# A change to a kernel

A Trainium2 kernel in raw Bass. Each change is traced through the code before it is run; then its result is given, and at the end why.

## The inputs

From the reference program:

~~~python
kernel_name = 'mk_gnn_preln_d2_gnn_r64_13ce04'
~~~

The reference program's inputs, by name, type and shape:

~~~text
x: float32 [50000, 256]
src: int32 [12500]
dst: int32 [12500]
edge_attr_64: float32 [12500, 64]
edge_weight: float32 [12500]
L0_gnn_weight: float32 [256, 256]
L1_gnn_Wq: float32 [256, 256]
L1_gnn_Wk: float32 [256, 256]
L1_gnn_Wv: float32 [256, 256]
L1_gnn_W1: float32 [64, 256]
L1_gnn_b1: float32 [256]
L1_gnn_W2: float32 [256, 8]
L1_gnn_b2: float32 [8]
L1_gnn_Wo: float32 [256, 256]
L1_gnn_bo: float32 [256]
~~~

## The kernel

This version passes the check below. Parts that the changes do not touch are left out, as marked.

~~~python
import concourse.bass as bass
import numpy as np
from concourse import mybir
from contextlib import ExitStack
N, E, D, H, FE = 50000, 12500, 256, 8, 64
HD = D // H
P = 128
J = 7
T = -(-E // P)
G = T // J
EP = T * P
GE = J * P
NC = D // P
GH = G * H
EPS = 1e-5
BIG = 1e30
PAD_DST = 65535
SKIP = 1000000.0
BR = 9
IDLE = (10, 4, 16, 5, 12, 3)
NROW = N // P
BULK = NROW // BR
REST = NROW - BULK * BR
TAIL = N - NROW * P
EARLY = G
LAG = J + 4
LAST_Q = T - LAG - 1
MIDDLE = EARLY + 24
PARTS = ((0, 4), (4, J))
EVEN, ODD = (J + 1) // 2, J // 2
HALVES = ((0, EVEN * P), (EVEN * P, GE))
QUARTERS = (0, 2 * P, 4 * P, GE - 2 * P)
def gnn_program(nc, x, dst, src, wgt, eattr, W, Wq, Wk, Wv, W1, b1, W2, b2, Wo, bo, out):
    f32 = mybir.dt.float32
    i32 = mybir.dt.int32
    bf16 = mybir.dt.bfloat16
    u16 = mybir.dt.uint16
    ALU = mybir.AluOpType
    ACT = mybir.ActivationFunctionType
    AX = mybir.AxisListType.X
    x1_d = nc.dram_tensor("x1", (EP, D), f32, kind="Internal").ap()
    h2_d = nc.dram_tensor("h2", (EP, D), f32, kind="Internal").ap()
    q_d = nc.dram_tensor("q", (EP, D), f32, kind="Internal").ap()
    srcf_d = nc.dram_tensor("src_f", (T, P), u16, kind="Internal").ap()
    end_d = nc.dram_tensor("run_end", (EP,), bf16, kind="Internal").ap()
    cont_d = nc.dram_tensor("cont", (EP + 1,), bf16, kind="Internal").ap()
    ctx = ExitStack()
    with ctx:
        def sb(name, shape, dt=f32):
            return ctx.enter_context(nc.sbuf_tensor(name, shape, dt))
        def pb(name, shape, dt=f32):
            return ctx.enter_context(nc.psum_tensor(name, shape, dt))
        def sem(name):
            return ctx.enter_context(nc.semaphore(name))
        def sem2(name):
            return [sem(name + "_0"), sem(name + "_1")]
        store = sb("store", [P, T * D])
        ringA = sb("ringA", [P, 2 * J * D])
# ... lines 59 to 68 left out
        ident = sb("ident", [P, P])
# ... lines 70 to 79 left out
        key_step = sb("key_step", [T + 1, 2, P + 1], bf16)
        first_k = sb("half_minus_first_dst", [T + 1, 1])
        wcol = sb("w_col", [P, T])
        scol = sb("src_col", [P, T])
        dg_i = sb("dst_gather", [P, T], i32)
        sg_i = sb("src_gather", [P, T], i32)
        out_i = sb("out_scatter", [P, T], i32)
        slot_i = sb("slot_gather", [P, T], i32)
        end_i = sb("run_end_after", [T, 1], i32)
        row_no = sb("row_no", [P, 1])
        sc_all = sb("scores", [P, J, G, H])
        st1 = sb("st1", [P, 2, J, 6])
        st2 = sb("st2", [P, 2, J, 6])
        mv1, mv2 = sb("mv1", [P, 2, J, 2]), sb("mv2", [P, 2, J, 2])
        sd1, rs1, nm1 = (sb(n, [P, 2, J]) for n in ("sd1", "rs1", "nm1"))
        sd2, rs2, nm2 = (sb(n, [P, 2, J]) for n in ("sd2", "rs2", "nm2"))
        pm = sb("pm", [P, J])
        pz = sb("pz", [P, J])
        first_i = sb("first_src", [P, 2 * J], i32)
# ... lines 99 to 106 left out
        same = [hid[:, :, :].rearrange("p c e -> p (c e)")[:, 0:GE], ringC[:, BR * D:BR * D + GE]]
        q_open = small[0:T, 0:D]
# ... lines 109 to 114 left out
        prod = rows.rearrange("p (j d) -> p j d", d=D)
        w_dstf, w_src, w_nxt, w_eq, w_fin, w_key, w_ne, w_pos, w_local, w_open, w_last = (
            ringB[0:T, k * P:(k + 1) * P] for k in range(11))
# ... lines 118 to 136 left out
        def goes_on(u):
            return flags[:, u * P:(u + 1) * P]
        def msg(u):
            return msgs[:, (u % 2) * D:(u % 2 + 1) * D]
        def A(u):
            return ringA[:, u * D:(u + 1) * D]
        def B(u):
            return ringB[:, u * D:(u + 1) * D]
        def C(u):
            return ringC[:, u * D:(u + 1) * D]
        def group(ring, b):
            return ring[:, b * J * D:(b + 1) * J * D].rearrange("p (j d) -> p j d", d=D)
        bank = [pb(f"bank{i}", [P, 512]) for i in range(8)]
        tau_ps = bank[7][:, 0:J]
        def keys_ps(j):
            return bank[7][:, j + 1:j + 1 + P]
# ... lines 153 to 156 left out
        s_tr, s_nxt, s_pro, pdve = sem("columns_in_psum"), sem("next_runs_step"), sem("columns_ready"), sem("dve_prologue")
        x_in = [sem(f"xsrc_in_{i}") for i in range(2 * J)]
        xd_in = [sem(f"xdst_in_{j}") for j in range(J)]
        bn1, var1, sq1, ln1, h1 = (sem(n) for n in ("stats1", "var1", "sqrt1", "rstd1", "h1_stored"))
# ... lines 161 to 170 left out
        st_x = [sem2("x1_stored_part0"), sem2("x1_stored_part1")]
        st_h = [sem2("h2_stored_part0"), sem2("h2_stored_part1")]
        st_q = sem2("q_stored_part")
        bulk_bo, bulk_sum = sem("bulk_filled_with_bo"), [sem(f"bulk_x_added_by_load_{i}") for i in range(4)]
        bulk_ld, bulk_st, bulk_add = ([sem(f"bulk_{n}_{i}") for i in range(4)] for n in ("loaded", "stored", "added"))
        t3, hT3, kv, v3, k3 = (sem(n) for n in (
            "hsrcT_in_psum", "hsrcT_ready", "kv_in_psum", "v_stored", "k_used"))
        o_in = [sem(f"h2_overlaid_{i}") for i in range(2 * J)]
        ql, end_in = sem2("q_loaded"), sem2("run_ends_in")
        s_end, end_out, open_in, open_out, open_to = (sem(n) for n in (
            "run_ends_ready", "run_ends_in_dram", "open_q_in", "open_q_in_dram", "open_q_in_ring"))
        same_rdy, qs, qc = (sem(n) for n in ("same_run_ready", "q_spread_in_psum", "q_spread_ready"))
        lag3, s_bo, s_reach = sem("dve_lag3"), sem("bo_parts_step"), sem("reach_of_carries")
        rb_free = sem("masks_in_ringB_used")
        s_flag, x_ps, x_sb, s_sm, pe_sm, act_sm, al_ps, s_al = (sem(n) for n in (
            "flags_in", "scoresT_in_psum", "scoresT_ready", "dve_softmax", "pe_softmax", "act_softmax",
            "alpha_in_psum", "alpha_ready"))
        x4, on4 = sem2("x1_loaded"), sem2("goes_on_in")
        s4a, s4, ag4, aT4, wo, o4 = (sem(n) for n in (
            "odd_weighted_v_ready", "even_weighted_v_ready", "attn_in_psum", "attnT_ready", "wo_in_psum", "out_rows_ready"))
        sc_out = sem("rows_scattered")
        def need(eng, s, value):
            if value > 0:
                eng.wait_ge(s, value)
        class Chain:
            def __init__(self, eng, s):
                self.eng, self.s, self.per, self.n = eng, s, None, 0
            def start(self, g):
                self.base = 0 if self.per is None else g * self.per
                self.n = 0
            def link(self, ins):
                self.n += 1
                ins.then_inc(self.s, 1)
                self.eng.wait_ge(self.s, self.base + self.n)
            def mark(self, ins):
                self.n += 1
                ins.then_inc(self.s, 1)
                return self.base + self.n
            def wait(self, value):
                self.eng.wait_ge(self.s, value)
            def end(self):
                assert self.per in (None, self.n)
                self.per = self.n
        def turns(turn, ahead=0, behind=1):
            for g in range(-ahead, G + behind):
                turn(g, g // 2, g % 2, lambda k: 0 <= g - k < G)
        def behind(k, g, h, b):
            return g - k, h + (b - k) // 2, (b - k) % 2
        def q_bank(t):
            return bank[0 if t > LAST_Q and (t - LAST_Q) % 2 else 4]
        def q_row(l, j):
            return C(j if l == G - 1 else J + j)
        def edge_rows(dram, g):
            return dram.rearrange("(t p) d -> p t d", p=P)[:, g * J:(g + 1) * J, :]
        xb = x[0:NROW * P, :].rearrange("(p n) d -> p (n d)", p=P)
        ob = out[0:NROW * P, :].rearrange("(p n) d -> p (n d)", p=P)
        def units(g):
            k = MIDDLE - EARLY
            return range(EARLY + k * g // G, EARLY + k * (g + 1) // G)
        HAD = [EARLY // 2 + (MIDDLE - EARLY) // 3] * 2 + [(MIDDLE - EARLY) // 3, 0]
        def bulk_at(u):
            if u < EARLY:
                return u % 2, u // 2
            if u < MIDDLE:
                k = u - EARLY
                return k % 3, k // 3 + (EARLY // 2 if k % 3 < 2 else 0)
            i, k = (0, 3, 1, 2)[(u - MIDDLE) % 4], (u - MIDDLE) // 4
            return i, k + HAD[i]
        def bulk_pieces(u, dram_b, dram):
            buf = bulk[bulk_at(u)[0]]
            if u < BULK:
                return [(buf[:, 0:BR * D], dram_b[:, u * BR * D:(u + 1) * BR * D])]
            return [(buf[:, 0:REST * D], dram_b[:, BULK * BR * D:NROW * D]),
                    (buf[0:TAIL, REST * D:(REST + 1) * D], dram[NROW * P:N, :])]
        def add_bo(eng, u):
            i, n = bulk_at(u)
            eng_ops = nc.gpsimd if eng is None else nc.vector
            for piece, _ in bulk_pieces(u, xb, x):
                rows_n = piece.shape[1] // D
                v = piece.rearrange("p (r d) -> p r d", d=D)
                ins = eng_ops.tensor_tensor(v, v, bob[0:piece.shape[0], None, :].to_broadcast([piece.shape[0], rows_n, D]), ALU.add)
                ins.then_inc(bulk_add[i], 1)
        BULK_STORES = [0] * 4
# ... lines 254 to 257 left out
        def _(sp):
            sp.dma_start(dst_i[:, :], dst[0:EP].rearrange("(t p) -> t p", p=P)).then_inc(s_idx, 16)
            sp.dma_start(nxt_i[:, :], dst[1:EP + 1].rearrange("(t p) -> t p", p=P)).then_inc(s_idx, 16)
            sp.dma_start(src_i[:, :], src.rearrange("(t p) -> t p", p=P)).then_inc(s_idx, 16)
            sp.dma_start(w_r[:, :], wgt.rearrange("(t p) -> t p", p=P)).then_inc(s_idx, 16)
# ... lines 263 to 270 left out
            for i in range(4):
                sp.dma_start(b2c[32 * i:32 * i + H, :], b2.rearrange("(p c) -> p c", c=1)).then_inc(s_mlp, 16)
            sp.dma_start(bob[:, :], bo[None, :].to_broadcast([P, D])).then_inc(s_mlp, 16)
            sp.wait_ge(s_key[0], 1)
            sp.dma_start(srcf_d, w_srch).then_inc(s_key[1], 16)
            sp.dma_start(cont_d[1:EP + 1].rearrange("(t p) -> t p", p=P), w_eqh).then_inc(s_key[1], 16)
            sp.dma_start(cont_d[0:1].rearrange("(a b) -> a b", a=1), w_zero).then_inc(s_key[1], 16)
            for m, sbuf in ((W, Wsb[:, :, :]), (Wq, Wqsb[:, :, :]), (Wo, Wosb[:, :, :]),
                            (Wk, Wkv[:, :, 0:D]), (Wv, Wkv[:, :, D:2 * D])):
                sp.dma_start(sbuf, m.rearrange("(c p) n -> p c n", p=P)).then_inc(s_wts, 16)
            sp.wait_ge(s_end, 1)
            sp.dma_start(end_d.rearrange("(t p) -> t p", p=P), w_endh).then_inc(end_out, 16)
            def bulk_load(u):
                i, n = bulk_at(u)
                need(sp, bulk_st[i], 16 * n)
                for piece, rows_in in bulk_pieces(u, xb, x):
                    sp.dma_start(piece, rows_in).then_inc(bulk_ld[i], 16)
            def bulk_store(u):
                i, n = bulk_at(u)
                if u < MIDDLE:
                    sp.wait_ge(bulk_add[i], n + 1)
                else:
                    sp.wait_ge(bulk_sum[i], 16 * (n - HAD[i] + (1 if u < BULK else 2)))
                for piece, rows_out in bulk_pieces(u, ob, out):
                    sp.dma_start(rows_out, piece).then_inc(bulk_st[i], 16)
            def edges(g, h, b, on):
                def rows_out(sem_ready, sem_st, dram, ring, k, part, rb):
                    l, lo, hi = g - k, PARTS[part][0], PARTS[part][1]
                    sp.wait_ge(sem_ready, J * l + hi)
                    sp.dma_start(edge_rows(dram, l)[:, lo:hi, :], group(ring, rb)[:, lo:hi, :]).then_inc(sem_st, 16)
                if on(-1):
                    a, _, ab = behind(-1, g, h, b)
# ... lines 303 to 310 left out
                    need(sp, eT_ps, a - 1)
                    sp.dma_start(ef[ab].rearrange("p (j f) -> p j f", f=FE), edge_rows(eattr, a)).then_inc(ef_in[ab], 16)
                if 0 <= g < EARLY:
                    bulk_load(g)
# ... lines 315 to 319 left out
                if on(0):
                    rows_out(x1r, st_x[0][b], x1_d, ringB, 0, 0, b)
            turns(edges, ahead=2, behind=3)
            def flags_in(a):
                sp.dma_start(flags[:, (a % 2) * GE:(a % 2 + 1) * GE], cont_d[a * GE:(a + 1) * GE][None, :]
                             .to_broadcast([P, GE])).then_inc(on4[a % 2], 16)
            def ends_in(a):
                sp.dma_start(run_ends[a % 2], end_d[a * GE:(a + 1) * GE][None, :].to_broadcast([P, GE])).then_inc(end_in[a % 2], 16)
            def q_in(a):
                sp.dma_start(group(ringA, a % 2), edge_rows(q_d, a)).then_inc(ql[a % 2], 16)
            sp.wait_ge(keys, T)
            for a in range(2):
                ends_in(a)
            bulk_load(EARLY)
            bulk_load(EARLY + 1)
            sp.wait_ge(h1, T)
            for i in range(2):
                sp.wait_ge(st_q[i], 32)
            for a in range(2):
                q_in(a)
            for a in range(2):
                sp.wait_ge(ql[a], 16)
            sp.wait_ge(open_in, 16)
            sp.dma_start(q_d.rearrange("(t p) d -> t p d", p=P)[:, P - 1, :], q_open).then_inc(open_out, 16)
            sp.wait_ge(open_out, 16)
            sp.dma_start(ringA[P - 1:P, :].rearrange("o (u d) -> o u d", d=D),
                         q_d.rearrange("(t p) d -> p t d", p=P)[P - 1:P, 0:2 * J, :]).then_inc(open_to, 16)
            bulk_load(EARLY + 2)
            sp.wait_ge(x1r, T)
            for i in range(2):
                for part in range(2):
                    sp.wait_ge(st_h[part][i], 16 * (G // 2))
            for k, fl in enumerate((f_cont, f_next)):
                sp.dma_start(fl, cont_d[k:EP + k].rearrange("(g e) -> g e", g=G)[:, None, :]
                             .to_broadcast([G, H, GE])).then_inc(s_flag, 16)
            for a in range(2):
                flags_in(a)
            for g in range(G):
                for u in units(g):
                    bulk_store(u)
                    if EARLY < u < MIDDLE - 2:
                        bulk_load(u + 2)
                if g + 2 < G:
                    sp.wait_ge(same_rdy, g + 1)
                    ends_in(g + 2)
                    sp.wait_ge(qs, J * (g + 1))
                    q_in(g + 2)
            for u in range(MIDDLE, BULK + 1):
                bulk_store(u)
            def attend(g, h, b, on):
                if on(-1):
                    a, ah, ab = behind(-1, g, h, b)
                    if a > 1:
                        need(sp, aT4, J * (a - 1))
                        flags_in(a)
                        need(sp, o4, J * (a - 1))
                        sp.dma_start(group(ringB, ab), edge_rows(x1_d, a)).then_inc(x4[ab], 16)
            turns(attend, ahead=1, behind=0)
        @block.gpsimd
        def _(pool):
            nc.gpsimd.memset(ident[:, :], 0.0).then_inc(s_cst2, 1)
            nc.gpsimd.iota(iota_i, pattern=[[1, P]], base=1, channel_multiplier=0).then_inc(s_cst2, 1)
            nc.gpsimd.iota(pos_i, pattern=[[1, P]], base=0, channel_multiplier=P).then_inc(s_cst2, 1)
# ... lines 383 to 385 left out
            nc.gpsimd.memset(b2c[:, :], 0.0).then_inc(s_cst2, 1)
            pool.wait_ge(s_cst2, 7)
            nc.gpsimd.affine_select(out=ident[:, :], in_=ident[:, :], compare_op=ALU.not_equal, fill=1.0, base=0,
                                    pattern=[[-1, P]], channel_multiplier=1).then_inc(s_cst, 1)
            nc.gpsimd.affine_select(out=diff[:, 0:T], in_=diff[:, 0:T], compare_op=ALU.not_equal, fill=1.0, base=0,
                                    pattern=[[-1, T]], channel_multiplier=1).then_inc(s_cst, 1)
            nc.gpsimd.affine_select(out=diff[:, T:T + 1], in_=diff[:, T:T + 1], compare_op=ALU.not_equal, fill=1.0, base=1 - T,
                                    pattern=[[0, 1]], channel_multiplier=1).then_inc(s_cst, 1)
            pool.wait_ge(s_cst, 3)
            nc.gpsimd.affine_select(out=diff[:, 0:T], in_=diff[:, 0:T], compare_op=ALU.not_equal, fill=-1.0, base=1,
                                    pattern=[[-1, T]], channel_multiplier=1).then_inc(s_cst, 1)
            def fetch(to, table, at, landed, **more):
                pool.indirect_dma_start(to, None, table, bass.IndirectOffsetOnAxis(ap=at, axis=0),
                                        **more).then_inc(landed, 16)
            def edges(g, h, b, on):
                a, ah, ab = behind(-3, g, h, b)
                d = g + 1
                if on(-3) and a < 2:
                    pool.wait_ge(s_first[ab], 16)
                if on(-3) and a == 2:
                    pool.wait_ge(s_pro, 1)
                for j in range(J):
                    if on(-3):
# ... lines 409 to 411 left out
                    if on(-1):
                        if d == 0 and j == 0:
                            pool.wait_ge(s_pro, 1)
                        need(pool, x1r, J * g + j + 1)
                        t = J * d + j
                        fetch(C(j), x, dg_i[:, t:t + 1], xd_in[j])
                    if j == 3 and 0 <= g < EARLY:
                        i, n = bulk_at(g)
                        if g == 0:
                            pool.wait_ge(s_mlp, 144)
                        pool.wait_ge(bulk_ld[i], 16 * (n + 1))
                        add_bo(None, g)
            turns(edges, ahead=3, behind=0)
            for i in range(2):
                for part in range(2):
                    pool.wait_ge(st_h[part][i], 16 * (G // 2))
            for t in range(T):
                if t == 4:
                    for i in range(2):
                        pool.wait_ge(st_q[i], 16 * G)
                    fetch(q_open, q_d, end_i[:, 0:1], open_in)
                need(pool, t3, t - 2 * J + 1)
                u = t % (2 * J)
                fetch(store[:, t * D:(t + 1) * D], h2_d, slot_i[:, t:t + 1], o_in[u],
                      bounds_check=EP - 1, oob_is_err=False)
            for u in range(MIDDLE, BULK + 1):
                pool.wait_ge(bulk_bo, u - MIDDLE + 1)
                for piece, rows_in in bulk_pieces(u, xb, x):
                    pool.dma_start(piece, rows_in, accum_op=ALU.add,
                                   max_dma_last_dim=BR * D * 2).then_inc(bulk_sum[bulk_at(u)[0]], 16)
            for i in range(4):
                pool.wait_ge(bulk_st[i], 16 * BULK_STORES[i])
            for t in range(T):
                pool.wait_ge(o4, t + 1)
                pool.indirect_dma_start(out, bass.IndirectOffsetOnAxis(ap=out_i[:, t:t + 1], axis=0),
                                        store[:, t * D:(t + 1) * D], None,
                                        bounds_check=N - 1, oob_is_err=False).then_inc(sc_out, 16)
            pool.wait_ge(sc_out, 16 * T)
        @block.scalar
        def _(act):
# ... lines 452 to 454 left out
            def edges(g, h, b, on):
# ... lines 456 to 458 left out
                def message(j):
                    of, k, t = (g, j + 2, J * g + j + 2) if j + 2 < J else (a, j + 2 - J, J * g + j + 2)
                    if not on(0 if j + 2 < J else -1):
                        return
                    need(act, ag, t - 1)
                    act.wait_ge(h1, t + 1)
                    nc.scalar.activation(msg((b * J + j) % 2)[:, None, :], store3[:, t:t + 1, :], ACT.Copy,
                                         scale=wcol[:, t:t + 1]).then_inc(msg_rdy, 1)
                def copy_q(t):
                    l, j = t // J, t % J
                    act.wait_ge(qp, t + 1)
                    for part, (lo, _) in enumerate(PARTS):
                        if j == lo and l < G - 1:
                            need(act, st_q[part], 16 * l)
                    nc.scalar.copy(q_row(l, j), q_bank(t)[:, 0:D]).then_inc(q2, 1)
                def hidden(half, c):
                    lo, hi = HALVES[half]
                    act.wait_ge(hid_ps, 4 * g + 2 * c + half + 1)
                    need(act, b_ps, g)
                    nc.scalar.activation(hid[:, c, lo:hi], bank[6 - half][:, 0:hi - lo], ACT.Relu,
                                         bias=b1c[:, c:c + 1]).then_inc(hid_sb, 1)
                def edge_feats():
                    act.wait_ge(eT_ps, g + 1)
                    nc.scalar.copy(eT[:, 0:ODD * P], bank[5][:, 0:ODD * P])
                    nc.scalar.copy(eT[0:FE, ODD * P:EVEN * P], bank[5][0:FE, ODD * P:EVEN * P]).then_inc(eT_sb, 1)
                def bias_copied():
                    act.wait_ge(b_ps, g + 1)
                    need(act, be_ps, g)
                    nc.scalar.activation(biasT, bank[6][:, 0:2 * P], ACT.Identity, bias=b2c[:, :]).then_inc(b_sb, 1)
                def bias_placed(l):
                    act.wait_ge(be_ps, l + 1)
                    halves = bank[6][:, 2 * P:4 * P].rearrange("p (k i n) -> p i k n", k=2, n=32)
                    for i in range(2):
                        nc.scalar.copy(sc_all[:, 4 * i:4 * i + 3:2, l, :], halves[:, i, :, 0:H])
                    nc.scalar.copy(sc_all[:, 1, l, :], halves[:, 2, 0, 0:H])
                    nc.scalar.copy(sc_all[:, 3:6:2, l, :], halves[:, 3, :, 0:H]).then_inc(be_sb, 1)
                def rows_out(ready, landed, dram, ring, l, part, rb):
                    lo, hi = PARTS[part]
                    act.wait_ge(ready, J * l + hi)
                    act.dma_start(edge_rows(dram, l)[:, lo:hi, :], group(ring, rb)[:, lo:hi, :]).then_inc(landed, 16)
                for j in range(J):
# ... lines 500 to 510 left out
                    if 0 <= t < T:
                        act.wait_ge(t2, t + 1)
                        need(act, qp, t - 1)
                        nc.scalar.copy(hT[t % 2], bank[3][:, 0:D].rearrange("p (c e) -> p c e", c=NC)).then_inc(hT2, 1)
                    if 0 < t <= T:
                        copy_q(t - 1)
                    if 1 <= j and on(-1):
                        if j == 1:
                            act.wait_ge(ln1, a + 1)
                        for k in range(j - 1, j if j < J - 1 else J):
                            nc.scalar.activation(store3[:, J * a + k:J * a + k + 1, :], A(ab * J + k)[:, None, :], ACT.Relu,
                                                 bias=nm1[:, ab, k:k + 1], scale=rs1[:, ab, k:k + 1]).then_inc(h1, 1)
                    if j == 2 and on(1):
                        act.wait_ge(var2, l + 1)
# ... lines 525 to 547 left out
                        if j == 5:
                            bias_copied()
            turns(edges, ahead=1, behind=3)
            for t in range(T + 1):
                if t < T:
                    act.wait_ge(t3, t + 1)
                    need(act, kv, t - 1)
                    nc.scalar.copy(hT[t % 2], bank[4 + t % 2][:, 0:D].rearrange("p (c e) -> p c e", c=NC)).then_inc(hT3, 1)
                if t > 0:
                    act.wait_ge(qs, t)
                    need(act, k3, t - 2)
                    nc.scalar.copy(msg(t - 1), bank[(t - 1) % 2][:, 0:D]).then_inc(qc, 1)
                    act.wait_ge(kv, t)
                    nc.scalar.copy(store[:, (t - 1) * D:t * D], bank[2 + (t - 1) % 2][:, 0:D]).then_inc(v3, 1)
            def fill(u):
                i, n = bulk_at(u)
                need(act, bulk_st[i], 16 * n)
                k = BR if u < BULK else REST + 1
                nc.scalar.copy(bulk[i][:, 0:k * D].rearrange("p (r d) -> p r d", d=D),
                               bob[:, None, :].to_broadcast([P, k, D])).then_inc(bulk_bo, 1)
            fill(MIDDLE)
            act.wait_ge(lag3, T)
# ... lines 570 to 576 left out
            for a in range(2):
                act.dma_start(group(ringB, a), edge_rows(x1_d, a)).then_inc(x4[a], 16)
            act.wait_ge(al_ps, 5)
            nc.scalar.copy(sc_all[:, 0:4, :, :], bank[4][:, 0:4 * GH].rearrange("p (j g n) -> p j g n", j=4, n=H)).then_inc(s_al, 1)
            act.wait_ge(s_al, 2)
            for t in range(1, T, 2):
# ... lines 583 to 589 left out
        def _(dve):
# ... lines 591 to 632 left out
            nc.vector.tensor_tensor_scan(w_local[:, ::-1], w_eq[:, ::-1], w_pos[:, ::-1], 0.0, ALU.mult, ALU.add)
            nc.vector.tensor_tensor_scan(w_open[:, ::-1], w_eq[:, ::-1], w_eq[:, ::-1], 1.0, ALU.mult, ALU.min).then_inc(s_nxt, 1)
            dve.wait_ge(s_tr, 6)
            pro.link(nc.vector.tensor_copy(line[:, 0:2, 0:T], bank[7][0:1, 0:2 * T].rearrange("o (k t) -> o k t", k=2)))
            ends = line[:, 2, :]
            nc.vector.tensor_tensor_scan(ends[:, 0:T][:, ::-1], line[:, 1, 0:T][:, ::-1],
                                         line[:, 0, 0:T][:, ::-1], 0.0, ALU.mult, ALU.add).then_inc(s_nxt, 1)
            dve.wait_ge(s_tr, 7)
            pro.link(nc.vector.tensor_copy(next_c, bank[7][0:T, 0:1]))
            pro.link(nc.vector.scalar_tensor_tensor(w_last, w_open, next_c, w_local, ALU.mult, ALU.add))
            nc.vector.tensor_copy(end_i[:, :], w_last[:, P - 1:P])
            nc.vector.tensor_scalar(w_endh, w_last, w_base, float(P - 1), ALU.subtract, ALU.min).then_inc(s_end, 1)
            dve.wait_ge(s_mlp, 144)
            dve.wait_ge(s_key[1], 48)
            norm1, norm2, slot = Chain(dve, step1), Chain(dve, step2), Chain(dve, kstep)
            def edges(g, h, b, on):
                a, ah, ab = behind(-1, g, h, b)
                l, lh, lb = behind(1, g, h, b)
                def add_x(g, h, b, j):
                    u = b * J + j
                    if g == 0 and j == 0:
                        dve.wait_ge(end_out, 16)
                    dve.wait_ge(xd_in[j], 16 * (g + 1))
                    for part, (lo, _) in enumerate(PARTS):
                        if j == lo:
                            need(dve, st_h[part][b], 16 * h)
                    need(dve, t2, J * (g - 2) + j + 1)
                    dve.wait_ge(w2p, J * g + j + 1)
                    nc.vector.scalar_tensor_tensor(B(u), bank[1 + u % 2][:, 0:D], 0.0, C(j), ALU.max, ALU.add).then_inc(x1r, 1)
                def stats2(g, b, j):
                    dve.wait_ge(x1r, J * g + j + 1)
                    if j == 0:
                        need(dve, var2, g - 1)
                    nc.vector.bn_stats(st2[:, b, j, :], B(b * J + j)).then_inc(bn2, 1)
# ... lines 667 to 672 left out
                                                         ALU.is_equal, ALU.mult, accum_out=pm[:, j:j + 1])
                    if j == J - 1:
                        slot.link(ins)
                        nc.vector.tensor_scalar(pz[:, :], pm[:, :], 0.0, SKIP, ALU.is_equal, ALU.mult)
                        slot.link(nc.vector.scalar_tensor_tensor(pm[:, :], tau_ps, float(P), pm[:, :], ALU.mult, ALU.add))
                        ins = nc.vector.scalar_tensor_tensor(slot_i[:, J * g:J * (g + 1)], pm[:, :], -float(P + 1), pz[:, :],
                                                             ALU.add, ALU.add)
                        slot.end()
                    ins.then_inc(keys_rd, 1)
                for j in range(J):
                    u, t = b * J + j, J * g + j
                    if j == 0 and on(-1):
                        dve.wait_ge(bn1, J * (a + 1))
                        for k in range(J):
                            ins = nc.vector.bn_aggr(mv1[:, ab, k, :], st1[:, ab, k, :])
                        ins.then_inc(var1, 1)
                    if on(0):
                        if j == 0:
                            dve.wait_ge(fl_in[b], 16 * (h + 1))
# ... lines 692 to 699 left out
                    if j == 1 and on(-1):
# ... lines 701 to 704 left out
                        nc.vector.scalar_tensor_tensor(nm1[:, ab, :], mv1[:, ab, :, 0], -1.0, rs1[:, ab, :],
                                                       ALU.mult, ALU.mult).then_inc(ln1, 1)
                    if on(-2):
                        n, nh, nb = behind(-2, g, h, b)
                        if j == 0:
                            need(dve, var1, n - 1)
                        dve.wait_ge(x_in[nb * J + j], 16 * (nh + 1))
                        nc.vector.bn_stats(st1[:, nb, j, :], A(nb * J + j)).then_inc(bn1, 1)
                    if j == 0 and on(1):
# ... lines 714 to 725 left out
                    if j == 3 and on(1):
# ... lines 727 to 730 left out
                        nc.vector.scalar_tensor_tensor(nm2[:, lb, :], mv2[:, lb, :, 0], -1.0, rs2[:, lb, :],
                                                       ALU.mult, ALU.mult).then_inc(ln2, 1)
                    if on(0):
                        slots(j)
            turns(edges, ahead=2, behind=2)
            def add_unit(u):
                i, n = bulk_at(u)
                dve.wait_ge(bulk_ld[i], 16 * (n + (1 if u < BULK else 2)))
                add_bo(dve, u)
            def same_run(a):
                dve.wait_ge(end_in[a % 2], 16 * (a // 2 + 1))
                need(dve, qs, J * (a - 1))
                nc.vector.tensor_scalar(same[a % 2], run_ends[a % 2], row_no[:, :], None, ALU.is_equal).then_inc(same_rdy, 1)
            def split_bo():
                scratch = hid[:, 1, :]
                w_bo, part = scratch[:, 0:D], scratch[:, D:D + P].bitcast(bf16)
                cut = Chain(dve, s_bo)
                cut.start(0)
                cut.link(nc.vector.tensor_copy(part, bob[:, :]))
                nc.vector.tensor_copy(bo_part[0:1, :], part[0:1, :])
                cut.link(nc.vector.tensor_tensor(w_bo, bob[:, :], part, ALU.subtract))
                cut.link(nc.vector.tensor_copy(part, w_bo))
                nc.vector.tensor_copy(bo_part[32:33, :], part[32:33, :])
                cut.link(nc.vector.tensor_tensor(w_bo, w_bo, part, ALU.subtract))
                nc.vector.tensor_copy(bo_part[64:65, :], w_bo[64:65, :])
            def pairs(g, h, b, on):
                if g == 1:
                    split_bo()
                if g == 2:
# ... lines 760 to 763 left out
                    nc.vector.tensor_reduce(col[:, 3:4], f_next, AX, ALU.min)
                    nc.vector.tensor_tensor_scan(from_start, f_cont, f_cont, 1.0, ALU.mult, ALU.min).then_inc(s_reach, 1)
                if g == 3:
                    nc.vector.tensor_tensor_scan(to_end[:, ::-1], f_next[:, ::-1], f_next[:, ::-1], 1.0,
                                                 ALU.mult, ALU.min).then_inc(s_reach, 1)
                if g == 4:
                    dve.wait_ge(s_reach, 2)
                    nc.vector.tensor_scalar(neg_start, from_start, -1.0, BIG, ALU.add, ALU.mult)
                    nc.vector.tensor_scalar(neg_end, to_end, -1.0, BIG, ALU.add, ALU.mult)
                if g == 0:
                    same_run(0)
                for j in range(J + 1):
                    if j < J:
                        t = J * g + j
                        dve.wait_ge(kv, t + 1)
                        dve.wait_ge(qc, t + 1)
                        nc.vector.tensor_tensor(prod[:, j, :], bank[6 + t % 2][:, 0:D], msg(t), ALU.mult).then_inc(k3, 1)
                    if j == 3 and g + 1 < G:
                        same_run(g + 1)
                    if j > 0:
                        dve.wait_ge(k3, J * g + j)
                        nc.vector.tensor_reduce(ssum[:, (j - 1) * H:j * H],
                                                prod[:, j - 1, :].rearrange("p (n e) -> p n e", e=HD),
                                                AX, ALU.add).then_inc(lag3, 1)
                    if j in (2, 5) and j // 3 < len(units(g)):
                        add_unit(units(g)[j // 3])
                dve.wait_ge(lag3, J * (g + 1))
                sc = sc_all[:, :, g:g + 1, :]
                nc.vector.scalar_tensor_tensor(sc, ssum[:, :].rearrange("p (j o n) -> p j o n", j=J, o=1),
                                               float(1.0 / np.sqrt(HD)), sc, ALU.mult, ALU.add).then_inc(x_sb, 1)
            turns(pairs, behind=0)
            sm = Chain(dve, s_sm)
# ... lines 796 to 852 left out
            def attend(g, h, b, on):
                a, ah, ab = behind(-1, g, h, b)
                def weigh(k):
                    if not on(-1) or not 0 <= k < J or (J * a + k) % 2:
                        return
                    u = ab * J + k
                    al = sc_all[:, k, a, :, None].to_broadcast([P, H, HD])
                    nc.vector.tensor_tensor(A(u).rearrange("p (n e) -> p n e", n=H),
                                            store[:, (J * a + k) * D:(J * a + k + 1) * D].rearrange("p (n e) -> p n e", n=H),
                                            al, ALU.mult).then_inc(s4, 1)
                def add_x1(g, h, b, j):
                    u = b * J + j
                    if j == 0:
                        dve.wait_ge(x4[b], 16 * (h + 1))
                    dve.wait_ge(wo, J * g + j + 1)
                    nc.vector.tensor_tensor(store3[:, J * g + j:J * g + j + 1, :], bank[2 + (J * g + j) % 4][:, None, 0:D],
                                            B(u)[:, None, :], ALU.add).then_inc(o4, 1)
                for j in range(J):
                    u, t = b * J + j, J * g + j
# ... lines 872 to 888 left out
        def _(pe):
            def mm(o, lhsT, rhs, start=True, stop=True):
                return nc.tensor.matmul(o, lhsT, rhs, start=start, stop=stop)
            pe.wait_ge(s_key[0], 1)
            for k, r in enumerate((w_dstf, w_src, w_r[:, :], w_fin)):
                nc.tensor.transpose(bank[5][:, k * T:(k + 1) * T], r, ident[0:T, 0:T]).then_inc(s_tr, 1)
            mm(bank[6][0:T + 1, 0:P], diff, w_key).then_inc(s_tr, 1)
            pe.wait_ge(s_nxt, 1)
            mm(bank[7][0:1, 0:T], w_local[:, 0:1], ident[0:T, 0:T])
            mm(bank[7][0:1, T:2 * T], w_open[:, 0:1], ident[0:T, 0:T]).then_inc(s_tr, 1)
            pe.wait_ge(s_nxt, 2)
            mm(bank[7][0:T, 0:1], line[:, 2, 1:T + 1], one_row[0:1, 0:1]).then_inc(s_tr, 1)
            pe.wait_ge(pdve, 12)
            pe.wait_ge(s_mlp, 144)
            pe.wait_ge(s_wts, 80)
            def edges(g, h, b, on):
                a, _, ab = behind(-1, g, h, b)
                def queries(t):
                    pe.wait_ge(hT2, t + 1)
                    need(pe, q2, t if t <= LAST_Q + 1 else t - 1)
                    for c in range(NC):
                        ins = mm(q_bank(t)[:, 0:D], hT[t % 2][:, c, :], Wqsb[:, c, :],
                                 start=(c == 0), stop=(c == NC - 1))
                    ins.then_inc(qp, 1)
                def edge_feats():
                    pe.wait_ge(ef_in[b], 16 * (h + 1))
                    need(pe, hid_sb, 4 * g)
                    for i in range(EVEN):
                        wide = min(2 * FE, J * FE - 2 * FE * i)
                        ins = nc.tensor.transpose(bank[5][0:wide, i * P:(i + 1) * P],
                                                  ef[b][:, 2 * FE * i:2 * FE * i + wide], ident[:, :])
                    ins.then_inc(eT_ps, 1)
                def hidden(c):
                    pe.wait_ge(eT_sb, g + 1)
                    need(pe, hid_sb, 4 * g + 2 * c)
                    need(pe, be_sb, g)
                    for half, (lo, hi) in enumerate(HALVES):
                        k = slice(half * FE, (half + 1) * FE)
                        mm(bank[6 - half][:, 0:hi - lo], W1sb[k, c * P:(c + 1) * P], eT[k, 0:hi - lo]).then_inc(hid_ps, 1)
                def bias():
                    pe.wait_ge(hid_sb, 4 * g + 4)
                    need(pe, b_sb, g)
                    for c in range(NC):
                        for i, lo in enumerate(QUARTERS):
                            ins = mm(bank[6][32 * i:32 * (i + 1), 0:2 * P], W2sb[:, c, :], hid[:, c, lo:lo + 2 * P],
                                     start=(c == 0), stop=(c == NC - 1))
                    ins.then_inc(b_ps, 1)
                def bias_to_edges():
                    pe.wait_ge(b_sb, g + 1)
                    for k in range(2):
                        ins = nc.tensor.transpose(bank[6][:, (2 + k) * P:(3 + k) * P], biasT[:, k * P:(k + 1) * P], ident[:, :])
                    ins.then_inc(be_ps, 1)
# ... lines 941 to 985 left out
            for t in range(T + 1):
                if t < T:
                    u = t % (2 * J)
                    pe.wait_ge(o_in[u], 16 * (t // (2 * J) + 1))
                    need(pe, hT3, t - 1)
                    for c in range(NC):
                        ins = nc.tensor.transpose(bank[4 + t % 2][:, c * P:(c + 1) * P],
                                                  store[:, t * D + c * P:t * D + (c + 1) * P], ident[:, :])
                    ins.then_inc(t3, 1)
                if t > 0:
                    v = t - 1
                    if v % J == 0:
                        pe.wait_ge(same_rdy, v // J + 1)
                        pe.wait_ge(ql[v // J % 2], 16 * (v // J // 2 + 1))
                        pe.wait_ge(open_to, 16)
                    need(pe, qc, v - 1)
                    mm(bank[v % 2][:, 0:D], same[v // J % 2][:, v % J * P:(v % J + 1) * P], A(v % (2 * J))).then_inc(qs, 1)
                    pe.wait_ge(hT3, v + 1)
                    need(pe, k3, v - 1)
                    need(pe, v3, v - 1)
                    for c in range(NC):
                        mm(bank[6 + v % 2][:, 0:D], hT[v % 2][:, c, :], Wkv[:, c, 0:D],
                           start=(c == 0), stop=(c == NC - 1))
                        ins = mm(bank[2 + v % 2][:, 0:D], hT[v % 2][:, c, :], Wkv[:, c, D:2 * D],
                                 start=(c == 0), stop=(c == NC - 1))
                    ins.then_inc(kv, 1)
# ... lines 1012 to 1018 left out
            def idle_work(n):
                for _ in range(n):
                    mm(bank[6][:, 0:D], ident[:, :], Wosb[:, 0, :])
# ... lines 1022 to 1040 left out
            def attend(g, h, b, on):
                def project(g, b, j):
                    t, v = J * g + j, b * J + j
                    pe.wait_ge(aT4, t + 1)
                    need(pe, o4, t - 3)
                    for c in range(NC):
                        mm(bank[2 + t % 4][:, 0:D], aT[v % 2][:, c, :], Wosb[:, c, :], start=(c == 0), stop=False)
                    mm(bank[2 + t % 4][:, 0:D], ones[:, :], bo_part[:, :], start=False).then_inc(wo, 1)
                for j in range(J):
                    if on(0):
# ... lines 1051 to 1063 left out
def kernel(**inputs):
# ... lines 1065 to 1084 left out
    args = [nc.dram_tensor(k, v.shape, _mybir.dt.from_np(v.dtype), kind="ExternalInput").ap() for k, v in arrays.items()]
    out = nc.dram_tensor("out_x", (N, D), _mybir.dt.float32, kind="ExternalOutput").ap()
# ... lines 1087 to 1090 left out
~~~

## The check

Each version is built for the chip and then run in the instruction-level simulator with its race detector on. The run must end, and the outputs must be finite and agree with the reference within bounds. A version can fail by a data race, a semaphore race, a deadlock, NaN or inf, wrong values, a read of memory that it has not written, or a refusal by the build. The simulator fills memory that was never written with NaN and refuses most reads of bytes that still belong to an earlier tile.

## Change 1, to the kernel above

~~~diff
--- before.py
+++ after.py
@@ -41,6 +41,7 @@
     x1_d = nc.dram_tensor("x1", (EP, D), f32, kind="Internal").ap()
     h2_d = nc.dram_tensor("h2", (EP, D), f32, kind="Internal").ap()
     q_d = nc.dram_tensor("q", (EP, D), f32, kind="Internal").ap()
+    open_d = nc.dram_tensor("q_open_rows", (T, D), f32, kind="Internal").ap()
     srcf_d = nc.dram_tensor("src_f", (T, P), u16, kind="Internal").ap()
     end_d = nc.dram_tensor("run_end", (EP,), bf16, kind="Internal").ap()
     cont_d = nc.dram_tensor("cont", (EP + 1,), bf16, kind="Internal").ap()
@@ -86,6 +87,7 @@
         out_i = sb("out_scatter", [P, T], i32)
         slot_i = sb("slot_gather", [P, T], i32)
         end_i = sb("run_end_after", [T, 1], i32)
+        qg_i = sb("q_gather", [P, J + T // 2], i32)
         row_no = sb("row_no", [P, 1])
         sc_all = sb("scores", [P, J, G, H])
         st1 = sb("st1", [P, 2, J, 6])
@@ -177,10 +179,11 @@
             "hsrcT_in_psum", "hsrcT_ready", "kv_in_psum", "v_stored", "k_used"))
         o_in = [sem(f"h2_overlaid_{i}") for i in range(2 * J)]
         ql, end_in = sem2("q_loaded"), sem2("run_ends_in")
-        s_end, end_out, open_in, open_out, open_to = (sem(n) for n in (
-            "run_ends_ready", "run_ends_in_dram", "open_q_in", "open_q_in_dram", "open_q_in_ring"))
+        s_end, end_out, open_in, open_out = (sem(n) for n in (
+            "run_ends_ready", "run_ends_in_dram", "open_q_in", "open_q_in_dram"))
         same_rdy, qs, qc = (sem(n) for n in ("same_run_ready", "q_spread_in_psum", "q_spread_ready"))
         lag3, s_bo, s_reach = sem("dve_lag3"), sem("bo_parts_step"), sem("reach_of_carries")
+        s_qg = sem("q_gather_ready")
         rb_free = sem("masks_in_ringB_used")
         s_flag, x_ps, x_sb, s_sm, pe_sm, act_sm, al_ps, s_al = (sem(n) for n in (
             "flags_in", "scoresT_in_psum", "scoresT_ready", "dve_softmax", "pe_softmax", "act_softmax",
@@ -225,8 +228,16 @@
         xb = x[0:NROW * P, :].rearrange("(p n) d -> p (n d)", p=P)
         ob = out[0:NROW * P, :].rearrange("(p n) d -> p (n d)", p=P)
         def units(g):
-            k = MIDDLE - EARLY
-            return range(EARLY + k * g // G, EARLY + k * (g + 1) // G)
+            k = MIDDLE - EARLY - 2
+            return range(EARLY + 2 + k * g // G, EARLY + 2 + k * (g + 1) // G)
+        def spread(t):
+            return t >= 2 * J and t % 2 == 0
+        def spreads(t):
+            return max(0, (t - 2 * J + 1) // 2)
+        def q_at(t):
+            return t if t < 2 * J else J + t // 2
+        def q_landed(t):
+            return 16 * (T // (2 * J) + t // (2 * J) + 1)
         HAD = [EARLY // 2 + (MIDDLE - EARLY) // 3] * 2 + [(MIDDLE - EARLY) // 3, 0]
         def bulk_at(u):
             if u < EARLY:
@@ -326,25 +337,22 @@
             def ends_in(a):
                 sp.dma_start(run_ends[a % 2], end_d[a * GE:(a + 1) * GE][None, :].to_broadcast([P, GE])).then_inc(end_in[a % 2], 16)
             def q_in(a):
-                sp.dma_start(group(ringA, a % 2), edge_rows(q_d, a)).then_inc(ql[a % 2], 16)
+                rows_in = group(ringA, a % 2)[:, a % 2::2, :]
+                sp.dma_start(rows_in[0:P - 1], edge_rows(q_d, a)[0:P - 1, a % 2::2, :]).then_inc(ql[a % 2], 16)
+                sp.dma_start(rows_in[P - 1:P], open_d[J * a + a % 2:J * (a + 1):2, :][None, :, :]).then_inc(ql[a % 2], 16)
             sp.wait_ge(keys, T)
-            for a in range(2):
+            for a in (2, 3):
                 ends_in(a)
-            bulk_load(EARLY)
-            bulk_load(EARLY + 1)
-            sp.wait_ge(h1, T)
+            for u in range(EARLY, EARLY + 2):
+                bulk_load(u)
+            for u in range(EARLY, EARLY + 2):
+                bulk_store(u)
             for i in range(2):
-                sp.wait_ge(st_q[i], 32)
-            for a in range(2):
-                q_in(a)
-            for a in range(2):
-                sp.wait_ge(ql[a], 16)
+                sp.wait_ge(st_q[i], 16 * G)
+            for u in range(EARLY + 2, EARLY + 4):
+                bulk_load(u)
             sp.wait_ge(open_in, 16)
-            sp.dma_start(q_d.rearrange("(t p) d -> t p d", p=P)[:, P - 1, :], q_open).then_inc(open_out, 16)
-            sp.wait_ge(open_out, 16)
-            sp.dma_start(ringA[P - 1:P, :].rearrange("o (u d) -> o u d", d=D),
-                         q_d.rearrange("(t p) d -> p t d", p=P)[P - 1:P, 0:2 * J, :]).then_inc(open_to, 16)
-            bulk_load(EARLY + 2)
+            sp.dma_start(open_d, q_open).then_inc(open_out, 16)
             sp.wait_ge(x1r, T)
             for i in range(2):
                 for part in range(2):
@@ -357,12 +365,17 @@
             for g in range(G):
                 for u in units(g):
                     bulk_store(u)
-                    if EARLY < u < MIDDLE - 2:
+                    if u < MIDDLE - 2:
                         bulk_load(u + 2)
                 if g + 2 < G:
-                    sp.wait_ge(same_rdy, g + 1)
-                    ends_in(g + 2)
-                    sp.wait_ge(qs, J * (g + 1))
+                    if g == 0:
+                        sp.wait_ge(open_out, 16)
+                    if g >= 2:
+                        sp.wait_ge(same_rdy, g - 1)
+                        ends_in(g + 2)
+                        sp.wait_ge(qs, spreads(J * (g + 1)))
+                    else:
+                        sp.wait_ge(k3, J * (g + 1))
                     q_in(g + 2)
             for u in range(MIDDLE, BULK + 1):
                 bulk_store(u)
@@ -425,15 +438,23 @@
             for i in range(2):
                 for part in range(2):
                     pool.wait_ge(st_h[part][i], 16 * (G // 2))
-            for t in range(T):
-                if t == 4:
+            lead = 4
+            for t in range(T + lead):
+                if t < T:
+                    need(pool, t3, t - 2 * J + 1)
+                    fetch(store[:, t * D:(t + 1) * D], h2_d, slot_i[:, t:t + 1], o_in[t % (2 * J)],
+                          bounds_check=EP - 1, oob_is_err=False)
+                v = t - lead
+                if v == 0:
                     for i in range(2):
                         pool.wait_ge(st_q[i], 16 * G)
+                    pool.wait_ge(h1, T)
+                    pool.wait_ge(s_qg, 1)
+                if v >= 0 and not spread(v):
+                    need(pool, k3, v - 2 * J + 1)
+                    fetch(A(v % (2 * J)), q_d, qg_i[:, q_at(v):q_at(v) + 1], x_in[v % (2 * J)])
+                if v == 5:
                     fetch(q_open, q_d, end_i[:, 0:1], open_in)
-                need(pool, t3, t - 2 * J + 1)
-                u = t % (2 * J)
-                fetch(store[:, t * D:(t + 1) * D], h2_d, slot_i[:, t:t + 1], o_in[u],
-                      bounds_check=EP - 1, oob_is_err=False)
             for u in range(MIDDLE, BULK + 1):
                 pool.wait_ge(bulk_bo, u - MIDDLE + 1)
                 for piece, rows_in in bulk_pieces(u, xb, x):
@@ -554,9 +575,11 @@
                     need(act, kv, t - 1)
                     nc.scalar.copy(hT[t % 2], bank[4 + t % 2][:, 0:D].rearrange("p (c e) -> p c e", c=NC)).then_inc(hT3, 1)
                 if t > 0:
-                    act.wait_ge(qs, t)
-                    need(act, k3, t - 2)
-                    nc.scalar.copy(msg(t - 1), bank[(t - 1) % 2][:, 0:D]).then_inc(qc, 1)
+                    if spread(t - 1):
+                        n = spreads(t - 1)
+                        act.wait_ge(qs, n + 1)
+                        need(act, k3, t - 4 if n > 1 else 0)
+                        nc.scalar.copy(msg(n), bank[n % 2][:, 0:D]).then_inc(qc, 1)
                     act.wait_ge(kv, t)
                     nc.scalar.copy(store[:, (t - 1) * D:t * D], bank[2 + (t - 1) % 2][:, 0:D]).then_inc(v3, 1)
             def fill(u):
@@ -679,6 +702,10 @@
                                                              ALU.add, ALU.add)
                         slot.end()
                     ins.then_inc(keys_rd, 1)
+                if g == -1:
+                    dve.wait_ge(s_tr, 8)
+                    nc.vector.tensor_copy(qg_i[:, 0:2 * J], bank[4][:, 2 * P:2 * P + 2 * J])
+                    nc.vector.tensor_copy(qg_i[:, 2 * J:], bank[4][:, 2 * P + 2 * J + 1:2 * P + T:2]).then_inc(s_qg, 1)
                 for j in range(J):
                     u, t = b * J + j, J * g + j
                     if j == 0 and on(-1):
@@ -738,8 +765,8 @@
                 dve.wait_ge(bulk_ld[i], 16 * (n + (1 if u < BULK else 2)))
                 add_bo(dve, u)
             def same_run(a):
-                dve.wait_ge(end_in[a % 2], 16 * (a // 2 + 1))
-                need(dve, qs, J * (a - 1))
+                dve.wait_ge(end_in[a % 2], 16 * (a // 2))
+                need(dve, qs, spreads(J * (a - 1)))
                 nc.vector.tensor_scalar(same[a % 2], run_ends[a % 2], row_no[:, :], None, ALU.is_equal).then_inc(same_rdy, 1)
             def split_bo():
                 scratch = hid[:, 1, :]
@@ -771,14 +798,20 @@
                     nc.vector.tensor_scalar(neg_start, from_start, -1.0, BIG, ALU.add, ALU.mult)
                     nc.vector.tensor_scalar(neg_end, to_end, -1.0, BIG, ALU.add, ALU.mult)
                 if g == 0:
-                    same_run(0)
+                    for u in range(EARLY, EARLY + 2):
+                        add_unit(u)
                 for j in range(J + 1):
                     if j < J:
                         t = J * g + j
                         dve.wait_ge(kv, t + 1)
-                        dve.wait_ge(qc, t + 1)
-                        nc.vector.tensor_tensor(prod[:, j, :], bank[6 + t % 2][:, 0:D], msg(t), ALU.mult).then_inc(k3, 1)
-                    if j == 3 and g + 1 < G:
+                        if spread(t):
+                            q_rows = msg(spreads(t))
+                            dve.wait_ge(qc, spreads(t) + 1)
+                        else:
+                            q_rows = A(t % (2 * J))
+                            dve.wait_ge(x_in[t % (2 * J)], q_landed(t))
+                        nc.vector.tensor_tensor(prod[:, j, :], bank[6 + t % 2][:, 0:D], q_rows, ALU.mult).then_inc(k3, 1)
+                    if j == 3 and 2 <= g + 1 < G:
                         same_run(g + 1)
                     if j > 0:
                         dve.wait_ge(k3, J * g + j)
@@ -898,6 +931,8 @@
             mm(bank[7][0:1, T:2 * T], w_open[:, 0:1], ident[0:T, 0:T]).then_inc(s_tr, 1)
             pe.wait_ge(s_nxt, 2)
             mm(bank[7][0:T, 0:1], line[:, 2, 1:T + 1], one_row[0:1, 0:1]).then_inc(s_tr, 1)
+            pe.wait_ge(s_end, 1)
+            nc.tensor.transpose(bank[4][:, 2 * P:2 * P + T], w_last, ident[0:T, 0:T]).then_inc(s_tr, 1)
             pe.wait_ge(pdve, 12)
             pe.wait_ge(s_mlp, 144)
             pe.wait_ge(s_wts, 80)
@@ -994,12 +1029,13 @@
                     ins.then_inc(t3, 1)
                 if t > 0:
                     v = t - 1
-                    if v % J == 0:
-                        pe.wait_ge(same_rdy, v // J + 1)
-                        pe.wait_ge(ql[v // J % 2], 16 * (v // J // 2 + 1))
-                        pe.wait_ge(open_to, 16)
-                    need(pe, qc, v - 1)
-                    mm(bank[v % 2][:, 0:D], same[v // J % 2][:, v % J * P:(v % J + 1) * P], A(v % (2 * J))).then_inc(qs, 1)
+                    if spread(v):
+                        a, n = v // J, spreads(v)
+                        if v < J * a + 2:
+                            pe.wait_ge(same_rdy, a - 1)
+                            pe.wait_ge(ql[a % 2], 32 * (a // 2))
+                        need(pe, qc, n - 1)
+                        mm(bank[n % 2][:, 0:D], same[a % 2][:, v % J * P:(v % J + 1) * P], A(v % (2 * J))).then_inc(qs, 1)
                     pe.wait_ge(hT3, v + 1)
                     need(pe, k3, v - 1)
                     need(pe, v3, v - 1)
~~~

### Trace

1. Hunks, in order.
- DRAM `open_d` (T,D) is added.
- SBUF `qg_i` [P,56] i32 is added (J+T//2 = 7+49).
- Semaphore `open_to` goes and `s_qg` comes.
- `units` covers 22 units from 16. Helpers `spread`, `spreads`, `q_at`, `q_landed` are new.
- SP: `q_in` loads only even tiles and takes partition 127 from `open_d`. Units 14 and 15 are stored early. The opening ringA loads go.
- SP loop: new waits before `ends_in` and `q_in`.
- Pool: gathers q rows into A slots on `x_in`, four tiles behind the store gathers.
- ACT: copies only spread tiles, to `msg(n)`.
- DVE: fills `qg_i` from bank 4; `same_run` starts at a=2; `prod` reads either `msg` or `A`.
- PE: one more transpose into bank 4, and spread matmuls only for even tiles from 14.

2. Constants: T=98, G=14, J=7, EARLY=14, MIDDLE=38. `spread(t)` holds for 14,16,…,96, which is 42 tiles. `spreads`: 14→0, 15→1, 16→1, 21→4, 98→42. These count the spread tiles below t.

3. Does `qg_i` hold the right columns? The first copy takes columns 256..269, tiles 0..13. The second takes 271, 273,…,353, tiles 15..97 odd, 42 columns into 14..55. `q_at(15)` = 7+7 = 14 and `q_at(97)` = 55. They agree.

4. Is `w_last` the wanted row? `end_i` copies its column P-1 and uses it as a q_d row, so `w_last` is global. `w_endh` is `w_last - w_base` capped at 127, and the old row 127 was replaced by the q of `end_i`. A direct gather by `w_last` therefore gives the value the spread gave. The fp32 transpose and the conversion to i32 keep whole numbers below 12544.

5. Order around the transpose. `pro.link` waits for `w_last`; `s_end` follows and PE waits for it. PE counts on `s_tr`: 4, 5, 6, 7, then the new one 8; DVE waits 8 at g=-1. The [98,128] input with `ident[0:T, 0:T]` gives [128,98], the same form as `w_dstf`. Could B(5) overwrite `w_last` (ringB columns 1280..1407) too soon? The first `add_x` is at g=0, after DVE waited for 8. Closed.

6. Bank 4 collision? Printed writers of bank 4 include `queries` and the later `t3` transposes. `queries(0)` needs `hT2`, which needs `t2`; the `t2` wait on ringB in `add_x` ties it to rows DVE makes at g=0. DVE read bank 4 at g=-1. The PSUM page wants engines kept apart by bank; this chain does so. PE lines 941 to 985 are left out.

7. `x_in` counts. Edge loading adds 16×7 per slot. Tile 0 then waits 16×8. Odd tile 15, slot 1, waits 16×(7+1+1)=144, its second q gather. Tile 97 waits 16×14 in slot 13. Even slots receive one q gather only and are waited for only at 128. No increment is shared between two gathers in flight, since `need(pool, k3, v - 2 * J + 1)` precedes reuse: v=15 needs k3≥2, tile 1 consumed.

8. Who frees ringA first? `h1 ≥ T` shows ACT has read every x row. All of `st_q` shows q_d is complete, and `s_qg` shows the offsets are. All three precede the first gather.

9. `q_in`. a=2 takes j=0,2,4,6, tiles 14,16,18,20; `open_d[14:21:2]` has 4 rows. a=3 takes j=1,3,5, tiles 22,24,26; rows 22,24,26. Shapes [127,4,256] and [1,4,256] match, and partitions do not overlap. Slots A(0,2,4,6) are free at k3≥7; A(8,10,12) at k3≥14. q_in(4) waits qs≥4, so tile 20's spread has read A(6). `ql`: two DMAs, full count 32 per group, a=13 waits 192 after groups 3,5,7,9,11,13. The DMA page makes intermediate values meaningless where DMAs share a semaphore; only the whole sum is waited for, and the next pair is issued after `qs`. Closed.

10. `same`. DVE makes same_run(2) at g=1, j=3: `end_in[0]`≥16, same_rdy=1. PE waits a-1=1 at v=14; for a=3 the first spread is v=22<23, so it waits too. `ends_in(4)` at SP g=2 waits same_rdy≥1, and same_run(4) waits 32 and qs≥4. `same[1]` in ringC is written at g=2, long after all `st_q`. `split_bo` at g=1 uses `hid[:, 1, :]`, while `same[0]` is the first 896 columns, chunk 0.

11. ACT and PE rotation. `msg(n)` replaces `msg(n-2)`, used by tile t-5; k3≥t-4 covers it. Bank n%2 waits qc≥n-1. Banks 0 and 1 from the edge phase are drained: q2 through `st_q`, and x1r through `st_h`, the store gathers and `o_in`.

12. Bulk. Unit 14 is buffer 0, n=7. SP loads it, DVE adds at the start of pairs, SP stores. Load 16 is buffer 2, n=0, after all `st_q`, which the old order also reached before that load. Load 17 (buffer 0, n=8) needs store 14. Then loads 18..37 come from u=16..35; load 19 (buffer 2, n=1) needs store 16. Each of 14..37 is loaded, added and stored once. units(0)={16}, units(1)={17,18}.

13. Deadlock? SP at store 14 waits for DVE to finish edges; SP has issued its own edge turns by then. DVE waits `bulk_ld`, already issued. Pool's `open_in` fetch at v=5 (t=9) needs no t3 or k3. Middle: k3(v) needs pool's iteration v+4, which needs t3≥v-9 and k3≥v-13, both earlier. SP g=0 needs unit 16 (DVE g=0, j=2) and k3≥7, then q_in(2) serves tile 14. At g=3 DVE's same_run(4) needs `ends_in(4)`, issued at SP g=2 without anything of g=3. The last, q_in(13) at g=11, has the same shape. No cycle.

14. `q_open` lifetime. Formerly `open_out` preceded the `f_cont` loads and every product; now it is waited for only before q_in(2). Does `small` share bytes with `ssum`, `f_cont` or similar? Those definitions are left out, so this stays open. `open_d` itself is written before its first read by `sp.wait_ge(open_out, 16)`.

15. The last weighing. No fault follows from the printed lines: counts, slots and orders agree at first, middle and last trips. The riskiest new access is the gather of q into ringA on reused `x_in`, closed by `need(pool, k3, v - 2 * J + 1)` and the `h1` and `st_q` waits. The residual doubt is a race over `small`, from the moved `open_out` wait. The forecast is a pass.

Verdict before the run: it passes the check (chance of passing: 77 in 100).

### Result

The version passed the check. It also gave the right result on a Trainium2 chip.

## Why change 1 passed

A near version failed with a data race:

~~~text
RaceCondition: Single-core race (core 0)
WRITE(q) without proper synchronization with prior op READ(q) that updates xsrc_in_7 to 128, but this WRITE only waited on xsrc_in_7 >= 112. Both are SDMA packets (numbered per (queue, engine) ring, over the whole run, in the order their producers registered them): prior is packet #216 on SWDGE queue 0 (qPoolDynamic) engine 15; current is packets on HWDGE queue of SP (qSPDynamicHW) engines 0,1,2,3,4,5,6,7,8,9,10,11,12,13 (#130 on engine 0): different DMA queues, and nothing but a waited semaphore orders packets across queues. Remedy: wait the earlier DMA's semaphore before issuing the later on [cut]
[cut]
~~~

From that version to this one:

~~~diff
--- before.py
+++ after.py
@@ -42,4 +42,5 @@
     h2_d = nc.dram_tensor("h2", (EP, D), f32, kind="Internal").ap()
     q_d = nc.dram_tensor("q", (EP, D), f32, kind="Internal").ap()
+    open_d = nc.dram_tensor("q_open_rows", (T, D), f32, kind="Internal").ap()
     srcf_d = nc.dram_tensor("src_f", (T, P), u16, kind="Internal").ap()
     end_d = nc.dram_tensor("run_end", (EP,), bf16, kind="Internal").ap()
@@ -337,5 +338,7 @@
                 sp.dma_start(run_ends[a % 2], end_d[a * GE:(a + 1) * GE][None, :].to_broadcast([P, GE])).then_inc(end_in[a % 2], 16)
             def q_in(a):
-                sp.dma_start(group(ringA, a % 2)[:, a % 2::2, :], edge_rows(q_d, a)[:, a % 2::2, :]).then_inc(ql[a % 2], 16)
+                rows_in = group(ringA, a % 2)[:, a % 2::2, :]
+                sp.dma_start(rows_in[0:P - 1], edge_rows(q_d, a)[0:P - 1, a % 2::2, :]).then_inc(ql[a % 2], 16)
+                sp.dma_start(rows_in[P - 1:P], open_d[J * a + a % 2:J * (a + 1):2, :][None, :, :]).then_inc(ql[a % 2], 16)
             sp.wait_ge(keys, T)
             for a in (2, 3):
@@ -350,5 +353,5 @@
                 bulk_load(u)
             sp.wait_ge(open_in, 16)
-            sp.dma_start(q_d.rearrange("(t p) d -> t p d", p=P)[:, P - 1, :], q_open).then_inc(open_out, 16)
+            sp.dma_start(open_d, q_open).then_inc(open_out, 16)
             sp.wait_ge(x1r, T)
             for i in range(2):
@@ -1031,5 +1034,5 @@
                         if v < J * a + 2:
                             pe.wait_ge(same_rdy, a - 1)
-                            pe.wait_ge(ql[a % 2], 16 * (a // 2))
+                            pe.wait_ge(ql[a % 2], 32 * (a // 2))
                         need(pe, qc, n - 1)
                         mm(bank[n % 2][:, 0:D], same[a % 2][:, v % J * P:(v % J + 1) * P], A(v % (2 * J))).then_inc(qs, 1)
~~~

The delicate table is `q_d`. The change makes Pool gather from it with `fetch(A(v % (2 * J)), q_d, ...)`, and nothing makes SP wait for the gathers that Pool issues after the `q_open` fetch before it stores `q_open`. Pool issues the `q_open` fetch at `v == 5`; tile 7's gather comes later, so `sp.wait_ge(open_in, 16)` says nothing about it.

The near version stored `q_open` into `q_d` on the SP queue. The message names that write against the read that raises `xsrc_in_7` to 128. That is slot 7's first q gather, above the seven edge loads' 16×7 = 112, the only value the write was known to follow. Passing code instead has `sp.dma_start(open_d, q_open)`, and `q_in` takes partition 127 from `open_d`. So `q_d` is only read once `st_q` is full, and `sp.wait_ge(open_out, 16)` orders the `open_d` store before its first read.

The rule comes from the message, "nothing but a waited semaphore orders packets across queues", and the Trainium skill's DMA page agrees. The kernel before the change also wrote `q_d` there, but no Pool q gather ran beside it: the first two `q_in` were awaited on `ql`, `open_in` covered the one fetch, and later `q_in` followed `open_out`.

The trace in hindsight. The forecast was right. Steps 8 and 14 came nearest: `st_q` completes `q_d` before the gathers, and `open_out` precedes reads of `open_d`. No step asked whether anything still writes `q_d` beside the gathers, the near version's fault; step 15 named slot reuse as the main risk instead.

Step 6 is false: "the `t2` wait on ringB in `add_x` ties it to rows DVE makes at g=0". That wait holds DVE behind PE, for group g-2: `need(dve, t2, J * (g - 2) + j + 1)`, which is no wait at g=0. Its ordering for bank 4 rested on left-out PE lines. The pass settles that doubt, and step 14's over `small`, for this run of the race detector; the chip run gave the right result as well.

To carry over. When a change adds gathers that read a DRAM table from another DMA queue, look for every later write to that table and the semaphore it waits on for each gather. A wait on one earlier gather does not cover those issued after it.
